# A change to a kernel

A Trainium2 kernel in raw Bass. Each change is traced through the code before it is run; then its result is given, and at the end why.

## The inputs

The reference program's inputs, by name, type and shape:

~~~text
x: float32 [32, 128, 128]
ctx_1024: float32 [32, 77, 128]
mask_Bx1xSxS2_ff1: float32 [32, 1, 128, 77]
L0_attn_Wq: float32 [128, 128]
L0_attn_Wk: float32 [128, 128]
L0_attn_Wv: float32 [128, 128]
L0_attn_Wo: float32 [128, 128]
L0_attn_gn_weight: float32 [128]
L0_attn_gn_bias: float32 [128]
L0_xattn_wq_w: float32 [128, 128]
L0_xattn_wq_b: float32 [128]
L0_xattn_wk_w: float32 [128, 128]
L0_xattn_wk_b: float32 [128]
L0_xattn_wv_w: float32 [128, 128]
L0_xattn_wv_b: float32 [128]
L0_xattn_wo_w: float32 [128, 128]
L0_xattn_wo_b: float32 [128]
L0_ffn_ln1_g: float32 [128]
L0_ffn_ln1_b: float32 [128]
L0_ffn_attn_w: float32 [128, 128]
L0_ffn_ln2_g: float32 [128]
L0_ffn_ln2_b: float32 [128]
L0_ffn_gate_w: float32 [8, 128]
L0_ffn_gate_proj: float32 [8, 512, 128]
L0_ffn_up_proj: float32 [8, 512, 128]
L0_ffn_down_proj: float32 [8, 128, 512]
L1_attn_W_write: float32 [128, 128]
L1_attn_W_read: float32 [128, 128]
L1_attn_decay: float32 []
L1_attn_log_alpha: float32 []
L1_xattn_Wq: float32 [128, 128]
L1_xattn_Wk: float32 [128, 128]
L1_xattn_Wv: float32 [128, 128]
L1_xattn_Wp: float32 [128, 128]
L1_xattn_bp: float32 [128]
L1_xattn_lq1: float32 [4]
L1_xattn_lk1: float32 [4]
L1_xattn_lq2: float32 [4]
L1_xattn_lk2: float32 [4]
L1_xattn_subln_w: float32 [8]
L1_ffn_Wg: float32 [8, 128]
L1_ffn_W1: float32 [8, 256, 128]
L1_ffn_W2: float32 [8, 128, 256]
L1_ffn_W3: float32 [8, 256, 128]
~~~

## The kernel

This version passes the check below. Parts that the changes do not touch are left out, as marked.

~~~python
import math
from collections import namedtuple
from contextlib import ExitStack
import concourse.bass as bass
import numpy as np
from concourse import mybir
F32 = mybir.dt.float32
F16 = mybir.dt.float16
BF16 = mybir.dt.bfloat16
I32 = mybir.dt.int32
ALU = mybir.AluOpType
ACT = mybir.ActivationFunctionType
# ... lines 13 to 15 left out
def build(nc, D, out):
    NB, S, C = D["x_tok"].shape[1], D["x_T"].shape[2], D["x_T"].shape[0]
    SK = D["ctx_T"].shape[2]
    GB = 4
    NG = NB // GB
    GN = GB * S
# ... lines 22 to 25 left out
    with ExitStack() as ctx:
# ... lines 27 to 31 left out
        x_tok = sb("x_tok_sb", [P, NB, C])
        x_Tp = sb("x_T_sb", [P, NB * S + 8])
        x_T = x_Tp[:, 8:].rearrange("p (b t) -> p b t", b=NB)
# ... lines 35 to 66 left out
        rows_d = nc.dram_tensor("choice_rows", (NB * S, C), F32, kind="Internal").ap()
        sums_d = nc.dram_tensor("choice_sums", (NB * S, C), F32, kind="Internal").ap()
# ... lines 69 to 74 left out
        def group(G):
            return slice(G * GB, (G + 1) * GB)
        def bank4(bank):
            return ps[:, bank, :].rearrange("p (b c) -> p b c", b=GB)
        def tokens_of(table, G):
            return table[G * GN:(G + 1) * GN, :].rearrange("(b t) c -> t b c", b=GB)
# ... lines 81 to 87 left out
        class Link:
            def __init__(self, e, done, before=0):
                self.e, self.done, self.n = e, done, before
            def __call__(self, ins):
                ins.then_inc(self.done, 1)
                self.n += 1
                self.e.wait_ge(self.done, self.n)
        L = signals("load", "proj x_T0 x_T1 picks cols mats decay x_tok later moe0 mask moe1")
# ... lines 96 to 99 left out
        normed = signal("x_normalized")
        LN_AT = {"ret": 0, "x0": NG, "moe": 2 * NG, "fin": 4 * NG, "mem": 5 * NG, "x1": 6 * NG, "choice": 7 * NG}
        NORMED = {"ret": 0, "x0": NG, "fin": 2 * NG, "mem": 3 * NG, "x1": 4 * NG, "choice": 5 * NG}
        xT_full, xT_free = signal("x_T_turned"), signal("x_T_renewed")
        RENEWED = {"ret": 0, "fin": NG, "mem": 2 * NG}
# ... lines 105 to 115 left out
        def layer_rstd(e, at, G):
            e.wait_ge(N.aggr, at + 1)
            e.tensor_scalar(veps[:, group(G)], mv[:, group(G), 1], EPS, None, ALU.add).then_inc(N.eps, 1)
            e.wait_ge(N.eps, at + 1)
            e.tensor_tensor(rstd[:, group(G)], veps[:, group(G)], minus_half[:, 0:GB], ALU.pow).then_inc(N.rstd, 1)
# ... lines 121 to 126 left out
        def x_tile(G):
            return lambda i: x_tok[:, G * GB + i, :]
        def turn(e, bank, src):
            for i in range(GB):
                ins = e.transpose(ps[:, bank, i * S:(i + 1) * S], src(i), ident)
            return ins
        def add_to_x(e, G, summand, times=1.0):
            return e.scalar_tensor_tensor(x_tok[:, group(G), :], x_tok[:, group(G), :], times, summand,
# ... lines 135 to 137 left out
        def loads_sync(e):
            e.dma_start(proj[:, :, :], D["proj"]).then_inc(L.proj, 16)
            e.dma_start(x_T[:, 0:16, :], D["x_T"][:, 0:16, :]).then_inc(L.x_T0, 16)
            e.dma_start(x_T[:, 16:32, :], D["x_T"][:, 16:32, :]).then_inc(L.x_T1, 16)
# ... lines 142 to 145 left out
            e.dma_start(x_tok[:, :, :], D["x_tok"]).then_inc(L.x_tok, 16)
# ... lines 147 to 174 left out
        def ret_tensor(e):
            def project(G, which):
# ... lines 177 to 180 left out
                if which == 0:
                    e.wait_ge(L.x_T0 if G < NG // 2 else L.x_T1, 16)
                    ins = e.matmul(ps[:, bank, :], W("ret_q"), x_T[:, group(G), :], start=True, stop=True)
                elif which == 1:
                    ins = e.matmul(ps[:, bank, :], W("ret_k"), x_T[:, group(G), :], start=True, stop=True)
                else:
                    for i in range(GB):
                        ins = e.matmul(ps[:, bank, i * S:(i + 1) * S], x_T[:, G * GB + i, :], W("ret_v"),
# ... lines 189 to 201 left out
            def values(b):
                G, i = divmod(b, GB)
                e.wait_ge(R.masked, 2 * b + 2)
                e.wait_ge(R.free7, 3 * G + 3)
                if G >= 2:
                    e.wait_ge(R.y_copied, G - 1)
                for j in range(2):
                    for g in range(4):
                        ins = e.matmul(ps[32 * g:32 * g + 32, 4 + G % 2, i * S:(i + 1) * S], vB[:, G % 2, i, g, j, :],
                                       aT[:, b % 2, g, j, :], start=j == 0, stop=j == 1)
                ins.then_inc(R.av, 1)
# ... lines 213 to 217 left out
            for b in range(NB + 1):
# ... lines 219 to 221 left out
                if b >= 1:
                    values(b - 1)
# ... lines 224 to 230 left out
            for G in range(NG + 2):
# ... lines 232 to 239 left out
                if G >= 2:
                    g = G - 2
                    e.wait_ge(normed, NORMED["ret"] + g + 1)
                    if g >= 2:
                        e.wait_ge(xT_free, RENEWED["ret"] + g - 1)
                    turn(e, 4 + g % 2, x_tile(g)).then_inc(xT_full, 1)
        def ret_vector(e):
# ... lines 247 to 282 left out
            e.wait_ge(L.x_tok, 16)
            for G in range(NG + 1):
                if G < NG:
                    e.wait_ge(R.out, G + 1)
                    add_to_x(e, G, bank4(G % 3)).then_inc(R.added, 1)
                    e.wait_ge(R.added, G + 1)
                    layer_stats(e, LN_AT["ret"] + G, G, x_tile(G))
                if G >= 1:
                    normalize(e, LN_AT["ret"] + G - 1, G - 1, x_tile(G - 1), x_tile(G - 1)).then_inc(normed, 1)
        def ret_scalar(e):
            def project(G, which):
# ... lines 294 to 299 left out
                if which == 0:
                    for j in range(2):
                        ins = e.activation(qB[:, s, j, :], ps[:, bank, :], ACT.Copy, scale=picks[:, j:j + 1])
                elif which == 1:
                    ins = e.copy(kT[:, s, :], ps[:, bank, :])
                else:
                    for i in range(GB):
# ... lines 307 to 309 left out
                        ins = e.copy(dst, ps[:, bank, i * C:(i + 1) * C].rearrange("p (g j d) -> p g j d", g=4, j=2))
                ins.then_inc(R.free7, 1)
            def affine(G):
                for b in range(G * GB, (G + 1) * GB):
                    ins = e.activation(yT[:, b, :], yT[:, b, :], ACT.Identity, scale=y_scale[:, b:b + 1],
# ... lines 315 to 321 left out
            for b in range(NB + 1):
                G, i = divmod(b, GB)
                if i == 0 and G >= 1:
                    e.wait_ge(R.av, b)
                    e.copy(yT[:, group(G - 1), :], bank4(4 + (G - 1) % 2)).then_inc(R.y_copied, 1)
# ... lines 327 to 332 left out
            for G in range(NG + 2):
                if G + 1 < NG:
                    affine(G + 1)
                if G >= 2:
                    g = G - 2
                    e.wait_ge(xT_full, RENEWED["ret"] + g + 1)
                    e.copy(x_T[:, group(g), :], bank4(4 + g % 2)).then_inc(xT_free, 1)
# ... lines 340 to 343 left out
        def ret_left(e):
            e.wait_ge(xT_free, RENEWED["ret"] + NG)
# ... lines 346 to 371 left out
        def jobs7(b):
            G, i = divmod(b, GB)
            jobs = ((("q", G + 1), ("k", G + 1)), (("V0", G + 1), ("V1", G + 1)), (("out", G - 1), ("V2", G + 1)),
                    (("renew", G - 2), None))[i]
            made = ("q", "k", "V0", "V1", "V2")
            return [job if job and (0 < job[1] < NG if job[0] in made else 0 <= job[1] < NG) else None for job in jobs]
        USE7 = {(what, 0): n for n, what in enumerate(("q", "k", "V0", "V1", "V2"))}
# ... lines 379 to 383 left out
        def x0_tensor(e):
            def job7(what, G):
# ... lines 386 to 388 left out
                if what == "q":
                    ins = e.matmul(ps[:, 7, :], W("x0_q"), x_T[:, group(G), :], start=True, stop=True)
                elif what == "k":
                    ins = e.matmul(ps[:, 7, 0:GB * SK], W("x0_k"), ctx_T[:, group(G), :], start=True, stop=True)
                elif what in ("V0", "V1", "V2"):
                    if what == "V0":
# ... lines 395 to 398 left out
                elif what == "out":
# ... lines 400 to 403 left out
                else:
                    e.wait_ge(normed, NORMED["x0"] + G + 1)
                    ins = turn(e, 7, x_tile(G))
# ... lines 407 to 428 left out
            def values(b):
                G, i = divmod(b, GB)
                e.wait_ge(X.exped, 2 * b + 2)
                if i == 0:
                    e.wait_ge(X.free7, USE7["V2", G] + 1)
                if b >= 2 and b % 2 == 0:
                    e.wait_ge(X.val_free, b // 2)
                for summing in range(2):
                    at = (2 * (b % 2) + summing) * S
                    for T in range(3):
                        for g in range(4):
                            ch = slice(32 * g, 32 * g + 32)
                            ins = e.matmul(ps[ch, 6, at:at + S],
                                           xmask[:, 4 if T else 3, ch] if summing else c_V[:, G % 2, T, i, ch],
                                           c_pT[:, b % 2, g, T, :], start=T == 0, stop=T == 2)
                ins.then_inc(X.val_full, 1)
# ... lines 445 to 450 left out
            for what in ("V0", "V1", "V2"):
                job7(what, 0)
            for b in range(X_LAST):
# ... lines 454 to 461 left out
                if 0 <= b - 1 < NB:
                    values(b - 1)
# ... lines 464 to 467 left out
        def x0_vector(e):
# ... lines 469 to 498 left out
            def add_up(G):
# ... lines 500 to 502 left out
                add_to_x(e, G, bank4(7)).then_inc(X.free7, 1)
                e.wait_ge(X.free7, n)
                layer_stats(e, LN_AT["x0"] + G, G, x_tile(G))
# ... lines 506 to 530 left out
        def x0_scalar(e):
            def job7(what, G):
# ... lines 533 to 536 left out
                if what == "q":
# ... lines 538 to 541 left out
                    ins = e.activation(c_qT[:, s, :], ps[:, 7, :], ACT.Identity, scale=Q_FACTOR, bias=qbias[:, 0:1])
                elif what == "k":
                    if G >= 2:
                        e.wait_ge(X.scored, 2 * GB * (G - 1))
                    for j in range(4):
                        ins = e.activation(c_kB[:, s, j, :, :], ps[:, 7, 0:GB * SK].rearrange("p (b k) -> p b k", b=GB),
                                           ACT.Identity, scale=picks[:, 2 + j:3 + j], bias=kbias[:, j:j + 1])
                elif what in ("V0", "V1", "V2"):
# ... lines 550 to 553 left out
                    for j in range(4):
# ... lines 555 to 557 left out
                        ins = e.copy(dst[:, :, :, j, :], src[:, :, :, j, :])
                else:
                    ins = e.copy(x_T[:, group(G), :], bank4(7))
                ins.then_inc(X.free7, 1)
            def exponentials(u):
# ... lines 563 to 566 left out
                e.activation(c_pT[:, b % 2, 2 * half:2 * half + 2, :, :].rearrange("p g t q -> p g (t q)"),
                             ps[:, 4:6, 0:3 * S], ACT.Exp, scale=-NEG).then_inc(X.exped, 1)
# ... lines 569 to 576 left out
            def normalized(G):
                e.wait_ge(X.shift, 2 * G + 2)
                for i in range(GB):
                    b = G * GB + i
                    ins = e.activation(x_tok[:, b, :], x_tok[:, b, :], ACT.Identity, scale=rstd[:, b:b + 1],
                                       bias=c_shift[:, b:b + 1])
                ins.then_inc(normed, 1)
            for what in ("q", "k", "V0", "V1", "V2"):
# ... lines 585 to 600 left out
        def x0_gpsimd(e):
# ... lines 602 to 612 left out
            def norm_shift(G):
                at = LN_AT["x0"] + G
                layer_rstd(e, at, G)
                e.tensor_scalar(c_shift[:, group(G)], mv[:, group(G), 0], -1.0, None, ALU.mult).then_inc(X.shift, 1)
                e.wait_ge(N.rstd, at + 1)
                e.wait_ge(X.shift, 2 * G + 1)
                e.tensor_tensor(c_shift[:, group(G)], c_shift[:, group(G)], rstd[:, group(G)],
# ... lines 620 to 624 left out
            for b in range(X_LAST):
# ... lines 626 to 628 left out
                if i == 1 and G < NG:
                    e.tensor_tensor(x_tok[:, group(G), :], x_tok[:, group(G), :],
# ... lines 631 to 635 left out
        def x0_sync(e):
            e.dma_start(c_mask[:, 0:GB, :], D["mask"][:, 0:GB, :]).then_inc(L.mask, 16)
            for G in range(2):
                e.dma_start(c_rep[:, G, :, :, :], D["ctx_win"][:, group(G), :, :]).then_inc(x0_in[G], 16)
            e.wait_ge(L.mask, 16)
            e.dma_start(c_mask[:, GB:, :], D["mask"][:, GB:, :]).then_inc(L.mask, 16)
            for G in range(NG - 2):
                e.wait_ge(X.full7, USE7["V2", G] + 1)
                e.dma_start(c_rep[:, G % 2, :, :, :], D["ctx_win"][:, group(G + 2), :, :]).then_inc(x0_in[G % 2], 16)
        def x0_left(e):
            e.wait_ge(X.free7, len(USE7))
        A_NAMES = ("nat_full nat_free split tr_full exped val_full sums_in val_free full2 free2 full3 free3 mT_full mT_free "
                   "keys z squares rms cN biased init lam rows_out sums_out")
        A, AB = second_life("x1", A_NAMES, R, R_END)
# ... lines 650 to 671 left out
        a_e2 = sb("x1_e2", [P, GN], scope=a1_scope)
        a_rr = sb("x1_rr", [P, GN], scope=a1_scope)
        a_cN = sb("x1_cN", [P, GN], scope=a1_scope)
        a1_scope.close()
# ... lines 676 to 682 stand in the diff
            first = table[:, 256 * att:256 * att + 256].rearrange("p (t j k) -> p j t k", t=2, j=4)
            return first, table[:, 512 + 52 * att:564 + 52 * att].rearrange("p (j k) -> p j k", j=4)
# ... lines 685 to 692 stand in the diff
            uses = {2: {("V0", 0): 0, ("V4", 0): 1, ("q", 0): 2}, 3: {("k", 0): 0, ("V1", 0): 1}}
            before = {}
            for w in range(-1, A_LAST):
                before[w] = len(uses[2]), len(uses[3])
                for bank, job in zip((2, 3), misc_of(w)):
                    if job:
                        uses[bank][job] = len(uses[bank])
# ... lines 700 to 705 left out
        def emptied(what, g):
            return A.free2 if (what, g) in USE2 else A.free3
        def fills(what, g):
# ... lines 709 to 715 stand in the diff
                if 0 <= w < NB:
                    e.wait_ge(A.exped, AB.exped + 4 * w + 3)
                if what == "q":
                    ins = e.matmul(ps[:, bank, :], W("x1_q"), x_T[:, group(g), :], start=True, stop=True)
                elif what == "k":
                    ins = e.matmul(ps[:, bank, 0:GB * SK], W("x1_k"), ctx_T[:, group(g), :], start=True, stop=True)
                elif what in ("V0", "V1"):
                    k0 = P * (what == "V1")
                    e.wait_ge(ctx_in[g % 2], 16 * (g // 2 + 1))
                    for i in range(GB):
                        ins = e.matmul(ps[:, bank, i * C:(i + 1) * C], ctx_r[:, g % 2, i, k0:k0 + P], W("x1_v"),
                                       start=True, stop=True)
                elif what == "V4":
                    for i in range(GB):
                        ins = e.matmul(ps[0:104, bank, i * C:(i + 1) * C], ctx_r[:, g % 2, i, 256:360], W("x1_v"),
                                       start=True, stop=True)
                elif what == "rms":
                    e.wait_ge(A.squares, AB.squares + 2 * g + 2)
                    ins = e.matmul(ps[:, bank, :], mean8, a_sq[:, :], start=True, stop=True)
                elif what == "out":
                    e.wait_ge(A.cN, AB.cN + g + 1)
                    for i in range(GB):
                        ins = e.matmul(ps[:, bank, i * C:(i + 1) * C], a_cN[:, i * S:(i + 1) * S], W("x1_o"),
                                       start=True, stop=True)
                else:
                    e.wait_ge(normed, NORMED["x1"] + g + 1)
                    ins = turn(e, bank, x_tile(g))
                ins.then_inc(filled(what, g), 1)
            def by_query(b, s, n, part):
                g, att = 2 * (1 - s % 2) + n, s // 2
                G, i = divmod(b, GB)
                u = 8 * b + 2 * s + n
                first, rest = heads_of(a_kB[32 * g:32 * g + 32, G % 2, i, :], att)
                q_g = a_qT[32 * g:32 * g + 32, G % 2, i * S:(i + 1) * S]
                to = ps[:, QUERY_BANKS[u % 3], 0:4 * SK].rearrange("p (j k) -> p j k", j=4)
                if part == 0:
                    if u >= 3:
                        e.wait_ge(A.nat_free, AB.nat_free + u - 2)
                    e.matmul(to[:, :, 0:64].rearrange("p j (t k) -> p j t k", t=2), q_g, first, start=True, stop=True)
                else:
                    e.matmul(to[:, :, 64:SK], q_g, rest, start=True, stop=True).then_inc(A.nat_full, 1)
# ... lines 757 to 781 left out
            def slot(w, s):
                asked, keyed = w + 1 < NB, 0 <= w < NB
                if asked:
                    by_query(w + 1, s, 0, 0)
# ... lines 786 to 792 stand in the diff
                    by_key(w, s, 1, False)
                    by_key(w, s, 1, True)
                if asked:
                    by_query(w + 1, s, 1, 1)
# ... lines 797 to 799 left out
            def values(b, att, summing):
                G, i = divmod(b, GB)
                if att == 0 and summing == 0:
                    e.wait_ge(A.exped, AB.exped + 4 * b + 4)
                    for what in ("V0", "V1", "V4"):
                        e.wait_ge(emptied(what, G), empties(what, G) + 1)
                    if b:
                        e.wait_ge(A.val_free, AB.val_free + b)
                terms = ((2 * att, 0, 0), (2 * att + 1, 1, 0), (4, 2 + att, 1 + att))
                dest = slice((2 * att + summing) * S, (2 * att + summing + 1) * S)
                for T, v, m in terms:
                    rows_T = slice(0, T_ROWS[T])
                    for g in range(4):
                        ch = slice(32 * g, 32 * g + 32)
                        ins = e.matmul(ps[ch, 6, dest],
                                       xmask[rows_T, m, ch] if summing else a_V[rows_T, G % 2, v, i, ch],
                                       a_pT[rows_T, b % 2, g, T, :], start=T == 2 * att, stop=T == 4)
                if att == 1 and summing == 1:
                    ins.then_inc(A.val_full, 1)
            def turn_peaks(b):
                if b:
                    e.wait_ge(A.exped, AB.exped + 4 * b)
                e.wait_ge(A.split, AB.split + 4 * b + 4)
                for g in range(4):
                    ins = e.matmul(ps[32 * g:32 * g + 32, 4, 0:S], a_part[:, b % 2, g, :], ident16[:, :],
# ... lines 825 to 831 stand in the diff
            e.wait_ge(A.init, AB.init + 3)
            for w in range(-1, A_LAST):
                if w + 1 < NB:
                    G = (w + 1) // GB
                    e.wait_ge(emptied("q", G), empties("q", G) + 1)
                    e.wait_ge(A.keys, AB.keys + G + 1)
                valued = 0 <= w - 1 < NB
                slot(w, 0)
# ... lines 840 to 858 stand in the diff
                e.wait_ge(A.nat_full, AB.nat_full + u + 1)
                if b >= 2:
                    e.wait_ge(A.split, AB.split + 4 * (b - 1))
# ... lines 862 to 864 left out
            def values_of(what, G):
                src = bank4(bank_of(what, G))
                e.wait_ge(filled(what, G), fills(what, G) + 1)
                if G >= 2:
                    e.wait_ge(A.val_full, AB.val_full + GB * (G - 1))
                if what == "V4":
                    for a in range(2):
                        ins = e.tensor_tensor(a_V[0:104, G % 2, 2 + a, :, :], src[0:104, :, :],
                                              xmask[0:104, 1 + a:2 + a, :].broadcast_to([104, GB, C]), ALU.mult)
                else:
                    ins = e.tensor_tensor(a_V[:, G % 2, int(what[1]), :, :], src,
                                          xmask[:, 0:1, :].broadcast_to([P, GB, C]), ALU.mult)
                ins.then_inc(emptied(what, G), 1)
# ... lines 878 to 884 left out
            def square_sum(G):
                e.wait_ge(filled("rms", G), fills("rms", G) + 1)
                e.tensor_tensor(a_rr[:, :], ps[:, bank_of("rms", G), :], a_e2[:, :], ALU.add).then_inc(
                    emptied("rms", G), 1)
            def scaled_context(G):
                e.wait_ge(A.rms, AB.rms + 2 * G + 2)
                if G:
                    e.wait_ge(filled("out", G - 1), fills("out", G - 1) + 1)
                e.scalar_tensor_tensor(a_cN[:, :], a_z[:, G % 2, :], sub_w[:, 0:1], a_rr[:, :], ALU.mult,
                                       ALU.mult).then_inc(A.cN, 1)
            def add_up(G):
                e.wait_ge(A.biased, AB.biased + G + 1)
                e.wait_ge(filled("out", G), fills("out", G) + 1)
# ... lines 898 to 904 stand in the diff
                for a in range(2):
# ... lines 906 to 913 stand in the diff
                chain(e.tensor_scalar(sub_w[:, :], col("subln_w"), 1.0 - LAM_INIT, None, ALU.mult))
                return
            for w in range(-1, A_LAST):
                G, i = divmod(w, GB)
                for s in range(4):
                    if w + 1 < NB:
                        peaks(w + 1, s, 0)
# ... lines 921 to 929 stand in the diff
                        values_of(*job)
                    if job and job[0] == "rms":
                        square_sum(job[1])
                    if job and job[0] == "out":
                        add_up(job[1])
# ... lines 935 to 947 stand in the diff
                    if G >= 2:
                        e.wait_ge(A.tr_full, AB.tr_full + 4 * GB * (G - 1))
                    e.mul(a_qT[:, G % 2, :], src, 0.5).then_inc(emptied(what, G), 1)
                elif what == "k":
                    if G:
                        e.wait_ge(A.keys, AB.keys + G)
                    e.copy(a_kT[:, :, :], src[:, 0:GB * SK].rearrange("p (b k) -> p b k", b=GB)).then_inc(
# ... lines 955 to 960 stand in the diff
                e.wait_ge(A.tr_full, AB.tr_full + 4 * b + s + 1)
                if b >= 2:
                    e.wait_ge(A.val_full, AB.val_full + b - 1)
                T = 0 if s < 2 else 2
                ins = e.activation(a_pT[:, b % 2, gs, T:T + 2, :],
                                   ps[:, 2 + 2 * pair:4 + 2 * pair, 0:2 * S].rearrange("p g (t q) -> p g t q", t=2),
                                   ACT.Exp)
                if s < 2:
                    ins = e.activation(a_pT[0:104, b % 2, gs, 4, :], ps[0:104, 2 + 2 * pair:4 + 2 * pair, 2 * S:3 * S],
                                       ACT.Exp)
                ins.then_inc(A.exped, 1)
            def squares(G):
                g = G % 2
                e.wait_ge(A.z, AB.z + 2 * GB * (G + 1))
                if G:
                    e.wait_ge(emptied("rms", G - 1), empties("rms", G - 1) + 1)
                e.activation(a_sq[:, :], a_z[:, g, :], ACT.Square).then_inc(A.squares, 1)
                e.activation(a_e2[:, :], a_LL[:, g, :], ACT.Square, scale=math.sqrt(EPS)).then_inc(A.squares, 1)
            def sums(b):
# ... lines 980 to 983 left out
                e.copy(a_L[:, b % 2, :, :], ps[:, 6, :].rearrange("p (a t q) -> p a t q", a=2, t=2)[:, :, 1, :]).then_inc(
                    A.sums_in, 1)
            def peaks_in(b):
# ... lines 987 to 989 left out
                e.copy(a_mT[:, b % 2, :], ps[:, 4, 0:S]).then_inc(A.mT_free, 1)
            if early:
                misc("k", 0)
                e.wait_ge(A.init, AB.init + 7)
                e.activation(lw[:, 10:12], lw[:, 8:10], ACT.Exp).then_inc(A.lam, 1)
                return
# ... lines 996 to 1017 stand in the diff
                if G >= 2:
                    e.wait_ge(A.tr_full, AB.tr_full + 4 * GB * (G - 1))
                for j in js:
# ... lines 1021 to 1052 left out
            if early == "tables":
# ... lines 1054 to 1063 left out
                e.wait_ge(L.later, LATER)
                return
            if early:
                spread_keys(0, early)
# ... lines 1068 to 1074 stand in the diff
                if i == 0 and 0 <= G - 1 < NG:
                    e.tensor_tensor(x_tok[:, group(G - 1), :], x_tok[:, group(G - 1), :],
                                    rows[:, 1:2, :].broadcast_to([P, GB, C]), ALU.add).then_inc(A.biased, 1)
                if w + 1 < NB:
                    split(w + 1)
                if i == 3 and 0 < G + 2 < NG:
                    spread_keys(G + 2, range(0, 2))
                if i in (0, 1) and 0 < G + 1 < NG:
                    spread_keys(G + 1, range(3 * i + 2, 3 * i + 5))
        def x1_early_sync(e):
# ... lines 1085 to 1097 stand in the diff
        y_scope = ExitStack()
        wc = sb("mem_wc", [P, P], scope=y_scope)
        m_sm = sb("mem_scalars", [P, 6], scope=y_scope)
        mT = sb("mem_mask", [P, P], scope=y_scope)
        mT0 = sb("mem_exp", [P, P], scope=y_scope)
        vC = sb("mem_v", [P, 2, GB, C], scope=y_scope)
# ... lines 1104 to 1106 left out
        def memory_sync(e):
            x1_early_sync(e)
            e.dma_start(w1, D["w1_T"]).then_inc(L.moe1, 16)
            e.dma_start(w3, D["w3_T"]).then_inc(L.moe1, 16)
# ... lines 1111 to 1122 stand in the diff
                        e.wait_ge(Y.v, YB.v + G - 1)
                    for i in range(GB):
                        ins = e.matmul(ps[:, s, i * C:(i + 1) * C], x_T[:, G * GB + i, :], wc[:, :],
                                       start=True, stop=True)
                    ins.then_inc(Y.v_full, 1)
                    if G >= 2:
                        e.wait_ge(Y.s, YB.s + G - 1)
                    for i in range(GB):
                        c0 = 8 + (G * GB + i) * S
# ... lines 1132 to 1138 stand in the diff
                    e.wait_ge(Y.v, YB.v + g + 1)
                    if g >= 2:
                        e.wait_ge(Y.added, YB.added + g - 1)
                    for i in range(GB):
# ... lines 1143 to 1153 stand in the diff
            x1_scalar(e, early=True)
            e.wait_ge(Y.chain, YB.chain + 2)
# ... lines 1156 to 1176 stand in the diff
            e.tensor_scalar(wc[:, :], ps[:, 7, 0:P], m_sm[:, 4:5], None, ALU.mult).then_inc(Y.wc, 1)
            e.wait_ge(Y.mask, YB.mask + 1)
            for G in range(NG + 2):
                if G < NG:
                    s = G % 2
                    e.wait_ge(Y.s_full, YB.s_full + G + 1)
                    if G >= 2:
                        e.wait_ge(Y.out, YB.out + G - 1)
                    e.tensor_tensor(sM[:, s, :, :], bank4(2 + s), mT[:, :].unsqueeze(1).broadcast_to([P, GB, S]),
                                    ALU.mult).then_inc(Y.s, 1)
                if 1 <= G <= NG:
                    g = G - 1
                    e.wait_ge(Y.out, YB.out + g + 1)
                    add_to_x(e, g, bank4(4 + g % 2), 2.0).then_inc(Y.added, 1)
                    e.wait_ge(Y.added, YB.added + g + 1)
                    layer_stats(e, LN_AT["mem"] + g, g, x_tile(g))
# ... lines 1193 to 1198 stand in the diff
                x1_gpsimd(e, early=range(G, G + 1))
                layer_rstd(e, LN_AT["mem"] + G, G)
        def memory_left(e):
            e.wait_ge(xT_free, RENEWED["mem"] + NG)
# ... lines 1203 to 1209 left out
        rows_out = [M.rows_out0, M.rows_out1, M.rows_out2]
# ... lines 1211 to 1257 left out
        def dense_tensor(e):
            for k in range(NG + 2):
                if k < NG:
# ... lines 1261 to 1264 left out
                    turn(e, s, lambda i: n1_t[:, s, i, :]).then_inc(M.t1, 1)
                if k >= 2:
# ... lines 1267 to 1270 left out
                    turn(e, 4 + G % 2, lambda i: n2_t[:, G % 3, i, :]).then_inc(M.t2, 1)
# ... lines 1272 to 1287 left out
        def dense_vector(e):
            layer_stats(e, AT1[0], 0, x_tile(0))
            for k in range(NG + 2):
                if k < NG:
                    if k >= 2:
                        e.wait_ge(M.t1, k - 1)
                    normalize(e, AT1[k], k, x_tile(k), lambda i: n1_t[:, k % 2, i, :]).then_inc(M.n1, 1)
                if k >= 2:
                    G = k - 2
                    if G >= 3:
                        e.wait_ge(rows_out[G % 3], 16 * (G // 3))
# ... lines 1299 to 1301 left out
                if k + 1 < NG:
                    layer_stats(e, AT1[k + 1], k + 1, x_tile(k + 1))
                if 1 <= k <= NG:
# ... lines 1305 to 1307 left out
                    e.tensor_tensor(hB[:, G % 3, :, :], bank4(2 + s), x_tok[:, group(G), :], ALU.add)
                    add_to_x(e, G, bank4(2 + s), 2.0).then_inc(M.xh, 1)
                    e.wait_ge(M.xh, G + 1)
                    layer_stats(e, AT2[G], G, lambda i: hB[:, G % 3, i, :])
        def dense_scalar(e):
            for k in range(NG + 2):
                if k < NG:
# ... lines 1315 to 1317 left out
                    e.activation(nT[:, k % 2, :, :], bank4(k % 2), ACT.Identity, scale=col("ln1_g"),
                                 bias=col("ln1_b")).then_inc(M.nT, 1)
                if k >= 2:
# ... lines 1321 to 1324 left out
                    e.activation(tT[:, G % 2, :], ps[:, 4 + G % 2, :], ACT.Identity, scale=col("ln2_g"),
# ... lines 1326 to 1336 left out
        def dense_sync(e):
            for G in range(NG):
                e.wait_ge(M.n2, G + 1)
                e.dma_start(tokens_of(moe_rows, G), n2_t[:, G % 3, :, :]).then_inc(rows_out[G % 3], 16)
# ... lines 1341 to 1454 left out
        def route_scalar(e):
            e.wait_ge(M.chain, DIFF)
            e.activation(lo_t[:, 1, :], lo_t[:, 0, :], ACT.Exp).then_inc(M.ex, 1)
# ... lines 1458 to 1512 left out
        def tiles_scalar(e):
            def turn_out(j):
# ... lines 1515 to 1517 left out
                e.activation(xgT[:, j % NX, :], ps[:, 6, 0:P], ACT.Identity, scale=col("ln2_g"),
                             bias=col("ln2_b")).then_inc(M.xT, 1)
            def weights_in(j):
# ... lines 1521 to 1523 left out
                e.copy(tile_w[:, j % 2, 0, :], gate_f[:, bass.ds(at, I0)])
                e.copy(tile_w[:, j % 2, 1, :], up_f[:, bass.ds(at, I0)]).then_inc(M.wide, 1)
# ... lines 1526 to 1553 left out
        def tiles_gpsimd(e):
# ... lines 1555 to 1560 left out
            for i in range(3):
                e.wait_ge(rows_out[i], 16 * len(range(i, NG, 3)))
# ... lines 1563 to 1574 left out
        def mix_sync(e):
            for i in range(NX):
                e.wait_ge(scattered[i], 16 * len(range(i, NT, NX)))
            for G in range(NG):
                if G >= 4:
                    e.wait_ge(M.mixed, 2 * (G - 3))
                for k in range(2):
                    e.dma_start(y2[:, G % 4, k, :, :],
                                tokens_of(moe_y[k * NB * S:(k + 1) * NB * S, :], G)).then_inc(y_in[G % 4], 16)
        def mix_vector(e):
            for G in range(NG):
# ... lines 1586 to 1588 left out
                for i in range(GB):
                    b = G * GB + i
                    ins = e.scalar_tensor_tensor(x_tok[:, b, :], y2[:, G % 4, 1, i, :], weight[:, 1, b:b + 1],
                                                 x_tok[:, b, :], ALU.mult, ALU.add)
                ins.then_inc(M.mixed, 1)
                e.wait_ge(M.mixed, 2 * G + 2)
                layer_stats(e, LN_AT["fin"] + G, G, x_tile(G))
        def mix_tensor(e):
            for G in range(NG):
                e.wait_ge(normed, NORMED["fin"] + G + 1)
                if G >= 2:
                    e.wait_ge(xT_free, RENEWED["fin"] + G - 1)
                turn(e, G % 2, x_tile(G)).then_inc(xT_full, 1)
        def mix_scalar(e):
            def scale(G):
                e.wait_ge(y_in[G % 4], 32 * (G // 4 + 1))
                for i in range(GB):
                    b = G * GB + i
                    ins = e.activation(y2[:, G % 4, 0, i, :], y2[:, G % 4, 0, i, :], ACT.Identity,
                                       scale=weight[:, 0, b:b + 1])
                ins.then_inc(M.scaled, 1)
            def normalized(G):
                e.wait_ge(M.shift, 2 * G + 2)
                for i in range(GB):
                    b = G * GB + i
                    ins = e.activation(x_tok[:, b, :], x_tok[:, b, :], ACT.Identity, scale=rstd[:, b:b + 1],
                                       bias=fin_shift[:, b:b + 1])
                ins.then_inc(normed, 1)
            def renew(G):
                e.wait_ge(xT_full, RENEWED["fin"] + G + 1)
                e.copy(x_T[:, group(G), :], bank4(G % 2)).then_inc(xT_free, 1)
            for G in range(NG + 3):
                if G < NG:
                    scale(G)
                if 0 <= G - 2 < NG:
                    normalized(G - 2)
                if 0 <= G - 3 < NG:
                    renew(G - 3)
        def mix_gpsimd(e):
            for G in range(NG):
                at = LN_AT["fin"] + G
                layer_rstd(e, at, G)
                e.tensor_scalar(fin_shift[:, group(G)], mv[:, group(G), 0], -1.0, None, ALU.mult).then_inc(M.shift, 1)
                e.wait_ge(N.rstd, at + 1)
                e.wait_ge(M.shift, 2 * G + 1)
                e.tensor_tensor(fin_shift[:, group(G)], fin_shift[:, group(G)], rstd[:, group(G)],
                                ALU.mult).then_inc(M.shift, 1)
        def moe_left(e):
            e.wait_ge(xT_free, RENEWED["fin"] + NG)
# ... lines 1638 to 1688 left out
        def select_tensor(e):
            e.wait_ge(L.later, LATER)
            for j in range(JR):
                ins = e.matmul(ps[:, 0, 0:TW], gate_pad[:, JR - 1 - j:JR - 1 - j + P],
                               x_T[:, BJ * j:BJ * (j + 1), :], start=j == 0, stop=j == JR - 1)
# ... lines 1694 to 1825 left out
        def select_scalar(e):
            e.wait_ge(Z.edge, 1)
            e.activation(eS[:, :], sA[:, :], ACT.Exp, bias=edge[:, NE1 + 1:NE1 + 2]).then_inc(Z.exp, 1)
# ... lines 1829 to 1881 left out
        def experts_scalar(e):
            for x in range(NE1):
                e.wait_ge(Z.xg_turned, x + 1)
                e.copy(c_xgT[:, x, :], ps[:, 4, :]).then_inc(Z.xT, 1)
                src = ps[:, 5, x * TILES * NE1:(x + 1) * TILES * NE1].rearrange("p (i e) -> p i e", e=NE1)
                e.wait_ge(Z.w_full, x + 1)
                e.activation(wS[:, x, :], src[:, :, x], ACT.Exp, bias=edge[:, x:x + 1]).then_inc(Z.w, 1)
# ... lines 1889 to 1893 left out
        def experts_vector(e):
# ... lines 1895 to 1913 left out
            for G in range(NG + 1):
                if G < NG:
                    e.wait_ge(back[G], 16)
                    layer_stats(e, at + G, G, x_tile(G))
                if G >= 1:
                    normalize(e, at + G - 1, G - 1, x_tile(G - 1), x_tile(G - 1)).then_inc(normed, 1)
        def experts_gpsimd(e):
            def gather(x):
                if x >= NXG:
                    e.wait_ge(Z.xg_turned, x - NXG + 1)
                for i in range(TILES):
                    n = x * TILES + i
                    e.indirect_dma_start(
                        out=c_xg[:, x % NXG, i, :], out_offset=None, in_=rows_d,
# ... lines 1928 to 1938 left out
            e.wait_ge(A.rows_out, AB.rows_out + 16 * NG)
            for x in range(NXG - 1):
                gather(x)
            e.wait_ge(A.sums_out, AB.sums_out + 16 * NG)
# ... lines 1943 to 1951 left out
        def experts_sync(e):
            e.wait_ge(Z.added, 16 * TILES * NE1)
            for G in range(NG):
                e.dma_start(x_tok[:, group(G), :], tokens_of(sums_d, G)).then_inc(back[G], 16)
            for G in range(NG):
                e.wait_ge(normed, NORMED["choice"] + G + 1)
                e.dma_start(out[:, group(G), :], x_tok[:, group(G), :]).then_inc(stored, 16)
# ... lines 1959 to 2079 left out
def kernel(**inputs):
# ... lines 2081 to 2083 left out
    B, S, C = i["x"].shape
# ... lines 2085 to 2128 left out
~~~

## The check

Each version is built for the chip and then run in the instruction-level simulator with its race detector on. The run must end, and the outputs must be finite and agree with the reference within bounds. A version can fail by a data race, a semaphore race, a deadlock, NaN or inf, wrong values, a read of memory that it has not written, or a refusal by the build. The simulator fills memory that was never written with NaN and refuses most reads of bytes that still belong to an earlier tile.

## Change 1, to the kernel above

~~~diff
--- before.py
+++ after.py
@@ -676,7 +676,7 @@
         ctx_in = [signal("ctx_even_landed"), signal("ctx_odd_landed")]
         LAM_INIT = 0.8 - 0.6 * math.exp(-0.3 * 4)
         T_ROWS = (P, P, P, P, 104)
-        A_LAST = NB + 6
+        A_LAST = NB + 8
         def keys_of(table, g, T):
             return table[32 * g:32 * g + 32, P * T:P * T + T_ROWS[T]]
         def heads_of(table, att):
@@ -685,8 +685,8 @@
         QUERY_BANKS = (0, 1, 7)
         def misc_of(w):
             G, i = divmod(w, GB)
-            jobs = ((("q", G + 1), ("V4", G)), (("V0", G + 1), ("renew", G - 2)),
-                    (("rms", G - 1), ("V1", G + 1)), (("out", G - 1), ("k", G + 2)))[i]
+            jobs = ((("q", G + 1), ("V4", G)), (("V0", G + 1), ("out", G - 2)),
+                    (("rms", G - 1), ("V1", G + 1)), (("renew", G - 2), ("k", G + 2)))[i]
             made = ("q", "k", "V0", "V1", "V4")
             return [(what, g) if (0 < g < NG if what in made else 0 <= g < NG) else None for what, g in jobs]
         def count_misc():
@@ -709,7 +709,7 @@
             return AB.full2 + USE2[what, g] if (what, g) in USE2 else AB.full3 + USE3[what, g]
         def empties(what, g):
             return AB.free2 + USE2[what, g] if (what, g) in USE2 else AB.free3 + USE3[what, g]
-        def x1_tensor(e, early=False):
+        def x1_tensor(e, early=None):
             def misc(w, what, g):
                 bank = bank_of(what, g)
                 e.wait_ge(emptied(what, g), empties(what, g))
@@ -786,7 +786,10 @@
                 if keyed:
                     by_key(w, s, 0, False)
                     by_key(w, s, 0, True)
-                if asked:
+                if asked and s % 2:
+                    by_query(w + 1, s, 0, 1)
+                    by_query(w + 1, s, 1, 0)
+                elif asked:
                     by_query(w + 1, s, 1, 0)
                     by_query(w + 1, s, 0, 1)
                 if keyed:
@@ -825,7 +828,7 @@
                                    start=True, stop=True)
                 ins.then_inc(A.mT_full, 1)
             if early:
-                for what in ("k", "V0", "V1", "V4"):
+                for what in early:
                     misc(-1, what, 0)
                 return
             misc(-1, "q", 0)
@@ -840,19 +843,19 @@
                 slot(w, 1)
                 if valued:
                     values(w - 1, 0, 0)
-                    values(w - 1, 0, 1)
                 slot(w, 2)
                 slot(w, 3)
                 for job in misc_of(w):
                     if job:
                         misc(w, *job)
                 if valued:
+                    values(w - 1, 0, 1)
                     values(w - 1, 1, 0)
                 if w + 1 < NB:
                     turn_peaks(w + 1)
                 if valued:
                     values(w - 1, 1, 1)
-        def x1_vector(e, early=False):
+        def x1_vector(e, early=None):
             def peaks(b, s, n):
                 g, att = 2 * (1 - s % 2) + n, s // 2
                 u = 8 * b + 2 * s + n
@@ -898,7 +901,11 @@
                 add_to_x(e, G, bank4(bank_of("out", G))).then_inc(emptied("out", G), 1)
                 e.wait_ge(emptied("out", G), empties("out", G) + 1)
                 layer_stats(e, LN_AT["x1"] + G, G, x_tile(G))
-            if early:
+            if early == "values":
+                for what in ("V0", "V1", "V4"):
+                    values_of(what, 0)
+                return
+            if early == "scalars":
                 chain = Link(e, A.init, AB.init + 3)
                 e.wait_ge(L.later, LATER)
                 e.wait_ge(A.init, AB.init + 3)
@@ -906,8 +913,6 @@
                     chain(e.tensor_tensor(lw[:, 4 * a:4 * a + 4], lams[:, 2 * a, :], lams[:, 2 * a + 1, :], ALU.mult))
                 for a in range(2):
                     chain(e.tensor_reduce(lw[:, 8 + a:9 + a], lw[:, 4 * a:4 * a + 4], AX.X, ALU.add))
-                for what in ("V0", "V1", "V4"):
-                    values_of(what, 0)
                 e.wait_ge(A.lam, AB.lam + 1)
                 chain(e.tensor_scalar(lw[:, 8:9], lw[:, 10:11], LAM_INIT, -1.0, ALU.add, ALU.mult))
                 chain(e.tensor_tensor(neg_lam[:, :], lw[:, 8:9], lw[:, 11:12], ALU.add))
@@ -921,9 +926,9 @@
                         peaks(w + 1, s, 1)
                     if s == 0 and 0 <= w - 2 < NB:
                         products(w - 2)
-                    if s == 0 and i == 3 and 0 <= G - 1 < NG:
-                        scaled_context(G - 1)
-                if i == 0 and 0 <= G - 2 < NG:
+                    if s == 3 and i == 0 and 0 <= G - 2 < NG:
+                        scaled_context(G - 2)
+                if i == 2 and 0 <= G - 2 < NG:
                     normalize(e, LN_AT["x1"] + G - 2, G - 2, x_tile(G - 2), x_tile(G - 2)).then_inc(normed, 1)
                 for job in misc_of(w):
                     if job and job[0] in ("V0", "V1", "V4"):
@@ -935,13 +940,7 @@
         def x1_scalar(e, early=False):
             def misc(what, G):
                 src = ps[:, bank_of(what, G), :]
-                if what not in ("q", "k", "rms", "renew"):
-                    return
-                if what == "rms":
-                    e.wait_ge(emptied(what, G), empties(what, G) + 1)
-                    e.activation(a_rr[:, :], a_rr[:, :], ACT.Ln).then_inc(A.rms, 1)
-                    e.wait_ge(A.rms, AB.rms + 2 * G + 1)
-                    e.activation(a_rr[:, :], a_rr[:, :], ACT.Exp, scale=-0.5).then_inc(A.rms, 1)
+                if what not in ("q", "k", "renew"):
                     return
                 e.wait_ge(filled(what, G), fills(what, G) + 1)
                 if what == "q":
@@ -955,6 +954,12 @@
                         emptied(what, G), 1)
                 else:
                     e.copy(x_T[:, group(G), :], bank4(bank_of(what, G))).then_inc(emptied(what, G), 1)
+            def log_of_squares(G):
+                e.wait_ge(emptied("rms", G), empties("rms", G) + 1)
+                e.activation(a_rr[:, :], a_rr[:, :], ACT.Ln).then_inc(A.rms, 1)
+            def inverse_root(G):
+                e.wait_ge(A.rms, AB.rms + 2 * G + 1)
+                e.activation(a_rr[:, :], a_rr[:, :], ACT.Exp, scale=-0.5).then_inc(A.rms, 1)
             def exponentials(b, s):
                 pair = s % 2
                 gs = slice(2 * pair, 2 * pair + 2)
@@ -996,22 +1001,22 @@
             misc("q", 0)
             for w in range(-1, A_LAST):
                 G, i = divmod(w, GB)
-                if 0 <= w < NB:
-                    for s in range(4):
+                for s in range(4):
+                    if 0 <= w < NB:
                         exponentials(w, s)
-                jobs = [job for job in misc_of(w) if job]
-                for job in jobs:
-                    if job[0] != "rms":
+                    if s == 1 and i == 0 and 0 <= G - 2 < NG:
+                        inverse_root(G - 2)
+                for job in misc_of(w):
+                    if job:
                         misc(*job)
+                if i == 3 and 0 <= G - 1 < NG:
+                    log_of_squares(G - 1)
                 if w + 1 < NB:
                     peaks_in(w + 1)
                 if 0 <= w - 1 < NB:
                     sums(w - 1)
                 if i == 1 and 0 <= G - 1 < NG:
                     squares(G - 1)
-                for job in jobs:
-                    if job[0] == "rms":
-                        misc(*job)
         def x1_gpsimd(e, early=None):
             def spread_keys(G, js):
                 e.wait_ge(emptied("k", G), empties("k", G) + 1)
@@ -1068,7 +1073,7 @@
                 return
             for w in range(-1, A_LAST):
                 G, i = divmod(w, GB)
-                if i == 0 and 0 <= G - 2 < NG:
+                if i == 2 and 0 <= G - 2 < NG:
                     layer_rstd(e, LN_AT["x1"] + G - 2, G - 2)
                 if 0 <= w - 2 < NB:
                     combine(w - 2)
@@ -1085,13 +1090,15 @@
             for G in range(2):
                 e.dma_start(ctx_r[:, G, :, :], D["ctx_rep"][:, group(G), :]).then_inc(ctx_in[G], 16)
         def x1_sync(e):
-            for G in range(NG):
+            for G in range(NG + 2):
                 if G + 2 < NG:
                     e.wait_ge(filled("V4", G), fills("V4", G) + 1)
                     e.dma_start(ctx_r[:, G % 2, :, :], D["ctx_rep"][:, group(G + 2), :]).then_inc(ctx_in[G % 2], 16)
-                e.wait_ge(normed, NORMED["x1"] + G + 1)
-                e.dma_start(tokens_of(rows_d, G), x_tok[:, group(G), :]).then_inc(A.rows_out, 16)
-                e.dma_start(tokens_of(sums_d, G), x_tok[:, group(G), :]).then_inc(A.sums_out, 16)
+                if G >= 2:
+                    done = G - 2
+                    e.wait_ge(normed, NORMED["x1"] + done + 1)
+                    e.dma_start(tokens_of(rows_d, done), x_tok[:, group(done), :]).then_inc(A.rows_out, 16)
+                    e.dma_start(tokens_of(sums_d, done), x_tok[:, group(done), :]).then_inc(A.sums_out, 16)
         def x1_left(e):
             e.wait_ge(emptied("renew", NG - 1), empties("renew", NG - 1) + 1)
         Y, YB = second_life("mem", "chain act mask wc_full wc v_full v s_full s out added", X, X_END)
@@ -1111,12 +1118,16 @@
             e.dma_start(w2, D["w2_T"]).then_inc(L.moe1, 16)
         def memory_tensor(e):
             e.matmul(ps[:, 7, 0:P], W("w_write"), W("w_read"), start=True, stop=True).then_inc(Y.wc_full, 1)
-            x1_tensor(e, early=True)
-            for what in ("V1", "V4"):
-                e.wait_ge(emptied(what, 0), empties(what, 0) + 1)
+            x1_tensor(e, early=("k",))
+            e.wait_ge(emptied("k", 0), empties("k", 0) + 1)
             e.wait_ge(Y.wc, YB.wc + 1)
             e.wait_ge(setup, EDGE)
-            for G in range(NG + 1):
+            def turn_back(g):
+                e.wait_ge(normed, NORMED["mem"] + g + 1)
+                if g >= 2:
+                    e.wait_ge(xT_free, RENEWED["mem"] + g - 1)
+                turn(e, 6 + g % 2, x_tile(g)).then_inc(xT_full, 1)
+            for G in range(NG + 3):
                 if G < NG:
                     s = G % 2
                     if G >= 2:
@@ -1132,7 +1143,7 @@
                         ins = e.matmul(ps[:, 2 + s, i * S:(i + 1) * S], x_Tp[:, c0 - 1:c0 - 1 + S],
                                        x_T[:, G * GB + i, :], start=True, stop=True)
                     ins.then_inc(Y.s_full, 1)
-                if G >= 1:
+                if 1 <= G <= NG:
                     g = G - 1
                     s = g % 2
                     e.wait_ge(Y.s, YB.s + g + 1)
@@ -1143,11 +1154,10 @@
                         ins = e.matmul(ps[:, 4 + s, i * C:(i + 1) * C], sM[:, s, i, :], vC[:, s, i, :],
                                        start=True, stop=True)
                     ins.then_inc(Y.out, 1)
-            for g in range(NG):
-                e.wait_ge(normed, NORMED["mem"] + g + 1)
-                if g >= 2:
-                    e.wait_ge(xT_free, RENEWED["mem"] + g - 1)
-                turn(e, 6 + g % 2, x_tile(g)).then_inc(xT_full, 1)
+                if G == NG:
+                    x1_tensor(e, early=("V0", "V1", "V4"))
+                if G >= 3:
+                    turn_back(G - 3)
         def memory_scalar(e):
             e.activation(m_sm[:, 0:1], col("decay"), ACT.Exp, scale=-1.0).then_inc(Y.act, 1)
             e.activation(m_sm[:, 4:5], col("log_alpha"), ACT.Exp).then_inc(Y.act, 1)
@@ -1156,21 +1166,23 @@
             e.activation(m_sm[:, 3:4], m_sm[:, 2:3], ACT.Ln).then_inc(Y.act, 1)
             e.wait_ge(Y.act, YB.act + 3)
             e.activation(mT0[:, :], diffs, ACT.Exp, scale=m_sm[:, 3:4]).then_inc(Y.act, 1)
-            for G in range(NG):
-                s = G % 2
-                e.wait_ge(Y.v_full, YB.v_full + G + 1)
-                if G >= 2:
-                    e.wait_ge(Y.out, YB.out + G - 1)
-                e.copy(vC[:, s, :, :], bank4(s)).then_inc(Y.v, 1)
-            for g in range(NG):
-                e.wait_ge(xT_full, RENEWED["mem"] + g + 1)
-                e.copy(x_T[:, group(g), :], bank4(6 + g % 2)).then_inc(xT_free, 1)
+            for G in range(NG + 3):
+                if G < NG:
+                    s = G % 2
+                    e.wait_ge(Y.v_full, YB.v_full + G + 1)
+                    if G >= 2:
+                        e.wait_ge(Y.out, YB.out + G - 1)
+                    e.copy(vC[:, s, :, :], bank4(s)).then_inc(Y.v, 1)
+                if G >= 3:
+                    g = G - 3
+                    e.wait_ge(xT_full, RENEWED["mem"] + g + 1)
+                    e.copy(x_T[:, group(g), :], bank4(6 + g % 2)).then_inc(xT_free, 1)
         def memory_vector(e):
             e.wait_ge(Y.act, YB.act + 1)
             chain = Link(e, Y.chain, YB.chain)
             chain(e.tensor_scalar(m_sm[:, 1:2], m_sm[:, 0:1], 1.0, None, ALU.add))
             chain(e.reciprocal(m_sm[:, 2:3], m_sm[:, 1:2]))
-            x1_vector(e, early=True)
+            x1_vector(e, early="scalars")
             e.wait_ge(Y.act, YB.act + 4)
             e.tensor_tensor(mT[:, :], mT0[:, :], causal, ALU.mult).then_inc(Y.mask, 1)
             e.wait_ge(Y.wc_full, YB.wc_full + 1)
@@ -1193,6 +1205,7 @@
                 if G >= 2:
                     g = G - 2
                     normalize(e, LN_AT["mem"] + g, g, x_tile(g), x_tile(g)).then_inc(normed, 1)
+            x1_vector(e, early="values")
         def memory_gpsimd(e):
             x1_gpsimd(e, early="tables")
             for G in range(NG):
~~~

### Trace

1. The hunks in order.
- `A_LAST` goes from NB+6 to NB+8.
- `misc_of` swaps slots. `out` (G-2) now stands at i=1 in bank 3, and `renew` (G-2) at i=3 in bank 2.
- `x1_tensor` takes a tuple for `early`. In odd slots the `by_query` parts are reordered (banks 0, 1, 7). `values(w-1,0,1)` moves behind the misc jobs (bank 6).
- `x1_vector` splits its early part into "scalars" and "values". `scaled_context` moves to s=3, i=0, and `normalize` to i=2.
- `x1_scalar` splits rms into `log_of_squares` (i=3) and `inverse_root` (i=0, s=1), both on `a_rr` and `A.rms`.
- `x1_gpsimd` runs `layer_rstd` at i=2. `x1_sync` stores two groups late.
- Memory phase: only `k` is early. `turn_back` (banks 6, 7) is woven into the loop on tensor and scalar. V0, V1 and V4 are filled at G == NG, and the vector values come last.

2. Sizes: the two x_T loads cover 32 blocks, so NB=32 and NG=8. `A_LAST`=40 and w runs -1..39. For group 7: rms at w=34, Ln at 35, inverse root and `scaled_context` at 36, `out` at 37, `normalize` at 38, `renew` at 39. All fall inside the range.

3. Do the bank counters still agree? Bank 2 has 3 initial uses, 7 q, 7 V0, 8 rms and 8 `renew` = 33. Before, it had 8 `out` instead, also 33. Bank 3 has 2 + 7 V4 + 8 `out` + 7 V1 + 7 k = 31, the same total. `emptied`, `fills` and `empties` look up by name, and every fill waits for the prior empty, so increments from different engines on `free2` or `free3` stay ordered. End values are unchanged.

4. Group g=0 in the x1 chain. `squares(0)` runs at w=5, rms at w=6, and `square_sum` writes `a_rr` at w=6. Scalar at w=7 waits for `emptied("rms")` and does Ln (rms count 1). At w=8 the Exp waits for 1 and gives 2. Vector at w=8, s=3 waits for 2. The next write of `a_rr` is `square_sum(1)` at w=10 on vector, after vector itself waited for the Exp and read the tile, and after its wait at w=9 for `out(0)`, which tensor fills only behind its wait for cN 1. `squares(1)` at w=9 waits for `emptied("rms",0)`. No access is left loose.

5. Can that chain deadlock? Vector blocks at w=8 after all its peaks. It needs scalar past `exponentials(8,1)`, which needs tensor slot(8,1), which of vector's w=8 needs only earlier peaks. Tensor's `out(0)` at w=9 waits for cN 1 from w=8. `add_up(0)` at w=9 raises the stats, gpsimd `layer_rstd(0)` is first in its w=10, and `normalize(0)` comes after the peaks in vector w=10. `renew(0)` at w=11 waits for that. Gpsimd's `layer_rstd(0)` at w=10 needs nothing of vector past w=9, whose split inputs came from gpsimd w=9. No cycle forms.

6. Could `a_z` be overwritten too early, now that `scaled_context` is later? It reads slot g%2 at w=4(g+2). Group g+2 starts with b=4(g+2), handled at w=4(g+2)+2. The body of `combine` is left out. On gpsimd, though, `layer_rstd(g)` precedes `combine(w-2)` in exactly that w, and its wait for the stats follows `add_up(g)` and so `scaled_context(g)` on vector. Products on vector follow by program order with the completed chain. The late read is covered whatever the hidden wait says.

7. PSUM banks 2 and 3. Misc waits for `exped` 4w+3, so exponentials s=0 and s=2 on those banks are done. `before[w]` is built by the same loop for the next slot; the by_key wait is hidden but its table is generated. For w ≥ 32 that exped wait falls away, but `values(31,0,0)` at w=32 already waited for 128 on `exped`, before `out(6)` at w=33.

8. `by_query` in odd s: part 1 of u now precedes part 0 of u+1. Banks are u%3 and (u+1)%3, different. Part 0 still waits `nat_free` ≥ u-2 for its own u, and `nat_full` rises in u order. Both parts of one u use the same 32 rows, so for one u its bank sees one row tile.

9. `values(w-1,0,1)` moved: it is a whole group with its own `start`, and each quadrant's groups stay sequential in bank 6. The Trainium skill's PSUM page says `first_mm` clears bits of the bank in the written quadrants, not data, so the finished columns stay. `a_pT` slot reuse at w+1 waits `val_full` ≥ w, met only after `values(w-1,1,1)`.

10. `x1_sync`: at G the ctx reload waits V4(G) (w=4G), and the store waits normed for G-2 (w=4G+2). The next reload's V4 is at 4G+4. V0(G+2) needs its data at 4G+5, loaded after w=4G. G=9 stores group 7, and the totals stay 16*NG.

11. Memory loop and `x_T`. Does `turn_back(G-3)` overwrite data still needed? Scores of group G read `x_Tp[:, c0 - 1:...]`, touching the last column of group G-1. Group G-1 is turned at iteration G+2, and scalar's copy waits for that `xT_full`. The Trainium skill's tensor-engine page says matmuls complete in program order, so the reads are finished. The column also keeps its old value as before. For G=0 it is the pad column.

12. Memory loop waits, G=3: tensor needs Y.v 2, Y.s 2, then Y.s 3 and Y.v 3, then Y.added 1, then normed 1. Vector's iteration 2 gives normed 1 after out(1). Scalar iteration 3 copies v(3), then waits for turn 0, which tensor issues in iteration 3. At G=10 the last turn is 7. Banks 6/7 wait for `xT_free` g-1, and bank 7's wc read is closed by `Y.wc`.

13. V0, V1, V4 at G=8: are banks 2 and 3 free? The same iteration waited Y.s 8, so vector read all scores. The removed V1/V4 waits are replaced by k's, which frees bank 3 before score 1. V4 waits for `free2` +1 from `values_of("V0")`, after vector's whole loop. Does that loop need a turn? It needs only s_full, out(7) and gpsimd's rstd; out(7) was issued already. Turns 5 to 7 are merely delayed. `L.later` was waited for in "scalars", before `xmask` is read.

14. Memory scope reuse: tensors of x1 written early outlived the memory phase before, so `a_V` and `ctx_r` do not overlap its tiles. `xT_free` NG follows every use of `vC`, `sM` and `wc`. `A.init` still climbs from 3 to 7 before lam.

15. Weighing: no step leaves a fault. The riskiest access is the later read of `a_z` by `scaled_context`, closed by `layer_rstd(e, LN_AT["x1"] + G - 2, G - 2)` standing before `combine(w - 2)` at i=2. Next is the in-loop renewal of `x_T`, closed by `xT_full`. The forecast is a pass, with residual doubt in the hidden lines.

Verdict before the run: it passes the check (chance of passing: 90 in 100).

### Result

The version passed the check. It also gave the right result on a Trainium2 chip.

## Why change 1 passed

A near version deadlocked:

~~~text
DeadlockException: Deadlock detected!
simulate(): machine quiescent with 23 timeline(s) still parked — deadlock:
  Core 0: PE waits for SP, SP waits for DVE, DVE waits for PE.
  Core 0: PE is stuck at I-8585 (Matmult, kernel.py:726): ctx_odd_landed (Sem164) is 16 and must be >= 32. SP I-142 (DMACopy, kernel.py:1096) would add 16, but comes 2 instructions after I-139, where SP is stuck; 2 more instructions would add to it.
  Core 0: SP is stuck at I-139 (DMACopy, kernel.py:1098): x_normalized (Sem117) is 32 and must be >= 33. DVE I-15073 (TensorScalarPtr, kernel.py:125) would add 1, but comes 34 instructions after I-15026, where DVE is stuck; 15 more instructions would add to it.
[cut]
~~~

From that version to this one:

~~~diff
--- before.py
+++ after.py
@@ -1091,11 +1091,13 @@
                 e.dma_start(ctx_r[:, G, :, :], D["ctx_rep"][:, group(G), :]).then_inc(ctx_in[G], 16)
         def x1_sync(e):
-            for G in range(NG):
+            for G in range(NG + 2):
                 if G + 2 < NG:
                     e.wait_ge(filled("V4", G), fills("V4", G) + 1)
                     e.dma_start(ctx_r[:, G % 2, :, :], D["ctx_rep"][:, group(G + 2), :]).then_inc(ctx_in[G % 2], 16)
-                e.wait_ge(normed, NORMED["x1"] + G + 1)
-                e.dma_start(tokens_of(rows_d, G), x_tok[:, group(G), :]).then_inc(A.rows_out, 16)
-                e.dma_start(tokens_of(sums_d, G), x_tok[:, group(G), :]).then_inc(A.sums_out, 16)
+                if G >= 2:
+                    done = G - 2
+                    e.wait_ge(normed, NORMED["x1"] + done + 1)
+                    e.dma_start(tokens_of(rows_d, done), x_tok[:, group(done), :]).then_inc(A.rows_out, 16)
+                    e.dma_start(tokens_of(sums_d, done), x_tok[:, group(done), :]).then_inc(A.sums_out, 16)
         def x1_left(e):
             e.wait_ge(emptied("renew", NG - 1), empties("renew", NG - 1) + 1)
~~~

The weakest place is SP's queue. `misc_of` puts V0(3) at w=9, and PE there waits for `ctx_odd_landed` ≥ 16·(3//2+1) = 32. Change 1 also moves `normalize` for group 0 from w=8 to w=10.

In the near version, SP reloads group 2, then waits in trip G=0 for `normed` ≥ 32+1 = 33 before it can reach the reload of group 3. That `normed` increment comes from DVE at w=10, behind PE's w=9. The message shows this: PE needs 32 and has 16, SP I-139 needs 33 and has 32, and DVE waits for PE. The DVE pair is cut; likely a wait for PE's next fill.

Here `if G >= 2:` with `done = G - 2` lets trips 0 and 1 issue the reloads of groups 2 and 3 after V4(0) and V4(1), the latter at w=4, with no `normed` wait between. Later, the store in trip G waits for w=4G+2. The following reload waits for V4(G+1) at w=4G+4, and its V0(G+3) comes at w=4G+9. The old kernel kept the undelayed stores safe because group 0 was normalized at w=8, before w=9.

The rule comes from the code and the message: one queue's waits block every later DMA on it.

The trace in hindsight. Step 10 decided it: it placed the store's `normed` at 4G+2 and V0(G+2) at 4G+5, both right on recount, though without running trip G=0 of the undelayed order. Step 5 tested the tensor, scalar, vector and gpsimd chain but not SP; step 10 supplied that.

False: step 5, "whose split inputs came from gpsimd w=9". At vector w=9, b=10, the wait is `AB.split + 4 * (b - 1)`, 36 above the base, so split(8) from gpsimd w=7.

Steps 6, 7 and 14 lean on left-out lines: `combine`, the by_key wait, and tile scopes. The passing run settles those doubts for the simulator, and the correct chip result is separate evidence.

To carry over. When a pipeline stage is moved later, check every in-order DMA queue that waits for that stage before issuing a load: where that stage in turn waits behind the load's consumer, the consumer must come after the moved stage, or the load must be issued ahead of the wait or on another queue.
